# A change to a kernel

A Trainium2 kernel in raw Bass. Each change is traced through the code before it is run; then its result is given, and at the end why.

## The inputs

From the reference program:

~~~python
kernel_name = 'mk_adj_seq_d2_adj_r2_86c053'
~~~

The reference program's inputs, by name, type and shape:

~~~text
x: float32 [4096, 128]
adj: int32 [4096, 4096]
L0_gnn_w_qkv: float32 [128, 384]
L0_gnn_w_proj: float32 [128, 128]
L0_gnn_b_proj: float32 [128]
L0_gnn_w1: float32 [128, 512]
L0_gnn_b1: float32 [512]
L0_gnn_w2: float32 [512, 128]
L0_gnn_b2: float32 [128]
L0_gnn_g1: float32 [128]
L0_gnn_be1: float32 [128]
L0_gnn_g2: float32 [128]
L0_gnn_be2: float32 [128]
L1_gnn_w_qkv: float32 [128, 384]
L1_gnn_w_proj: float32 [128, 128]
L1_gnn_b_proj: float32 [128]
L1_gnn_w1: float32 [128, 512]
L1_gnn_b1: float32 [512]
L1_gnn_w2: float32 [512, 128]
L1_gnn_b2: float32 [128]
L1_gnn_g1: float32 [128]
L1_gnn_be1: float32 [128]
L1_gnn_g2: float32 [128]
L1_gnn_be2: float32 [128]
~~~

## The kernel

This version passes the check below. Parts that the changes do not touch are left out, as marked.

~~~python
from contextlib import ExitStack
import concourse.bass as bass
from concourse import mybir
ALU = mybir.AluOpType
ACT = mybir.ActivationFunctionType
AXIS = mybir.AxisListType
F32 = mybir.dt.float32
F32R = mybir.dt.float32r
BF16 = mybir.dt.bfloat16
I32 = mybir.dt.int32
U32 = mybir.dt.uint32
P = 128
N = 4096
HEADS, HD = 8, 16
PAIRS = HEADS // 2
FF = 512
LAYERS = 2
EPS = 1e-5
SCALE = HD ** -0.5
MASKED = -(2.0 ** 100)
FAR = 69.0
LOWEST = -3e38
TILE = 512
NB = N // TILE
NS = TILE // P
MT = N // P
CHUNK = 512
NC = N // CHUNK
KROWS = 3 * HD
BROWS = KROWS + 2
VW = HD + 1
A_BANKS = 3
P_SLOTS = 4
Q_SLOTS = 3
M_SLOTS = 6
N_SLOTS = 8
ADJ_SLOTS = 4
LAG = 2
LEAD = 16
PASSES = NB * 2
UNITS = NS * NC * 4
JOBS, JOB_AT = [], {}
def _turn(p):
    for pair in (p % 2 * 2, p % 2 * 2 + 1):
        JOB_AT["turn", p // 2, pair] = len(JOBS)
        JOBS.append(("turn", p, 0, 0, pair))
for _p in range(PASSES):
    for _u in range(UNITS):
        if _p > 0 and _u == 4:
            _turn(_p - 1)
        _q, _mb, _j = _u // (4 * NC), _u // 4 % NC, _u % 4
        JOB_AT["score", _p, _q, _mb, _j] = len(JOBS)
        JOBS.append(("score", _p, _q, _mb, _j))
_turn(PASSES - 1)
NJ = len(JOBS)
FIRST_JOBS = UNITS + 2 + LEAD
STEPS = PASSES * MT
def jobs_before(t):
    p, r = t // MT, t % MT
    return min(FIRST_JOBS + p * (UNITS + 2) + 4 * r + min(r, 2), NJ)
def step_of_job(j):
    return (j - FIRST_JOBS) * MT / (UNITS + 2)
def visit_jobs(v):
    p, q, mb = v // (NS * NC), v // NC % NS, v % NC
    return JOB_AT["score", p, q, mb, 0], JOB_AT["score", p, q, mb, 3]
C_QK, C_V, C_PROJ, C_W1, C_W2 = 0, 1024, 1152, 1280, 1792
C_BP, C_B2, C_G1, C_BE1, C_G2, C_BE2, C_B1 = 2304, 2432, 2560, 2561, 2562, 2563, 2564
WCOLS = 2568
S_Q, S_K, S_ONES = 0, 1, 2
def gnn_kernel(nc, x, adj, adj_t, weights, signs, ident, ident_f, out):
    ctx = ExitStack()
    with ctx:
        def sb(name, shape, dt):
            return ctx.enter_context(nc.sbuf_tensor(name, shape, dt))
        def sem(name):
            return ctx.enter_context(nc.semaphore(name))
        q_dram = nc.dram_tensor("q_dram", (NB, P, PAIRS, TILE), F32, kind="Internal").ap()
        m01_dram = nc.dram_tensor("m01_dram", (NB * MT, P, TILE), I32, kind="Internal").ap()
        mn_dram = nc.dram_tensor("mn_dram", (NB * NS * NC, P, CHUNK), BF16, kind="Internal").ap()
        mt_dram = nc.dram_tensor("mt_dram", (NB * MT, P, TILE), BF16, kind="Internal").ap()
        o_dram = nc.dram_tensor("attn_dram", (NB, P, 2, TILE), F32, kind="Internal").ap()
        idb = sb("idb", [P, P], BF16)
        idf = sb("idf", [P, P], F32)
# ... lines 84 to 88 left out
        q_t = sb("q_t", [P, Q_SLOTS, PAIRS, TILE], F32R)
        v_sb = sb("v_sb", [P, MT * HEADS * VW + 16], F32)
        v_rows = v_sb[:, 0:MT * HEADS * VW].rearrange("p (t h d) -> p t h d", t=MT, d=VW)
        adj_in = sb("adj_in", [P, ADJ_SLOTS, CHUNK], I32)
        mask01 = sb("mask01", [P, M_SLOTS, TILE], I32)
        mask_n = sb("mask_n", [P, N_SLOTS, CHUNK], BF16)
        spill = sb("spill", [P, A_BANKS, TILE], BF16)
        pmax = sb("pmax", [P, 2, NS * 4, NC], F32)
        neg = sb("neg", [P, NS * 4], F32)
        neg_hi = sb("neg_hi", [P, NS * 4], F32)
        stage = sb("stage", [P, NS * 2, P], F32)
        o_sb = sb("o_sb", [P, 2, TILE], F32)
        arena = sb("arena", [P, P_SLOTS * 4 * TILE + MT * TILE // 2], F32)
        p_buf = arena[:, 0:P_SLOTS * 4 * TILE].rearrange("p (s j c) -> p s j c", s=P_SLOTS, j=4)
        mask_t = arena[:, P_SLOTS * 4 * TILE:].bitcast(BF16).rearrange("p (s c) -> p s c", s=MT)
        at = [0]
        def carve(cols):
            a = arena[:, at[0]:at[0] + cols]
            at[0] += cols
            return a
# ... lines 109 to 127 left out
        PS = ctx.enter_context(nc.psum_tensor("PS", [P, 8, TILE], F32))
        ps_b, ps_o, ps_a = PS[:, 0:4, :], PS[:, 4, :], PS[:, 5:8, :]
        loaded, w_here, x_copied, set_up, phase_end = (
            sem("loaded"), sem("w_here"), sem("x_copied"), sem("set_up"), sem("phase_end"))
# ... lines 132 to 136 left out
        q_stored = [sem("q_stored_0"), sem("q_stored_1")]
        q_loaded = [sem(f"q_loaded_{i}") for i in range(Q_SLOTS)]
        adj_loaded = [sem(f"adj_loaded_{i}") for i in range(ADJ_SLOTS)]
        mn_stored = [sem(f"mn_stored_{i}") for i in range(N_SLOTS)]
        mn_loaded = [sem(f"mn_loaded_{i}") for i in range(N_SLOTS)]
        adjt_loaded = [sem(f"adjt_loaded_{i}") for i in range(M_SLOTS)]
        n_made, mask01_made, t_made, p_masked = sem("n_made"), sem("mask01_made"), sem("t_made"), sem("p_masked")
        m01_stored, mt_stored = [sem(f"m01_stored_{i}") for i in range(M_SLOTS)], sem("mt_stored")
        mt_loaded = [sem(f"mt_loaded_{i}") for i in range(4)]
        a_scored, a_done, neg_ready = sem("a_scored"), sem("a_done"), sem("neg_ready")
        half_added = sem("half_added")
        b_scored, b_exped, pv_done, o_kept = sem("b_scored"), sem("b_exped"), sem("pv_done"), sem("o_kept")
        o_stored = [sem("o_stored_0"), sem("o_stored_1")]
        o_loaded, o_turned, attn_ready = sem("o_loaded"), sem("o_turned"), sem("attn_ready")
        attn_turned, attn_kept, proj_ready = sem("attn_turned"), sem("attn_kept"), sem("proj_ready")
        hid_ready, gelu_done, ff_ready, x3_ready, out_stored = (
            sem("hid_ready"), sem("gelu_done"), sem("ff_ready"), sem("x3_ready"), sem("out_stored"))
        def phase_barrier(eng, n):
            eng.drain().then_inc(phase_end, 1)
            eng.wait_ge(phase_end, 5 * n)
        NV = PASSES * NS * NC
        def visit_step(v):
            return step_of_job(visit_jobs(v)[0])
        def tile_of(v):
            return v // (2 * NS * NC) * NS * NC + v % (NS * NC)
        def rows_made(L, v):
            return L == 0 and v // (NS * NC) % 2 == 0
        ROWS_MADE = [sum(rows_made(0, u) for u in range(v)) for v in range(NV + 1)]
        def rows_loads(L, v):
            before = sum(not rows_made(l, u) for l in range(L) for u in range(v % N_SLOTS, NV, N_SLOTS))
            return before + sum(not rows_made(L, u) for u in range(v % N_SLOTS, v + 1, N_SLOTS))
        def rows_stores(v):
            return sum(rows_made(0, u) for u in range(v % N_SLOTS, v + 1, N_SLOTS))
        def pooled(L, t):
            return L > 0 or t // MT % 2 == 1 or t % 2 == 1
        def made(L, t):
            return L == 0 and t // MT % 2 == 0
        POOLED = [[sum(pooled(L, u) for u in range(t)) for t in range(STEPS + 1)] for L in range(LAYERS)]
        MADE = [sum(made(0, u) for u in range(t)) for t in range(STEPS + 1)]
        def masked_before(L, t):
            return sum(POOLED[l][STEPS] for l in range(L)) + POOLED[L][t]
        def fills(L, t):
            return sum(len(range(t % M_SLOTS, STEPS, M_SLOTS)) for _ in range(L)) + t // M_SLOTS + 1
        def stores(t):
            return sum(made(0, u) for u in range(t % M_SLOTS, t + 1, M_SLOTS))
        NTT = NB * MT
        block = ctx.enter_context(nc.Block())
        @block.sync
        def _(sp):
            sp.dma_start(out.rearrange("(a b) c -> a (b c)", a=P), x.rearrange("(a b) c -> a (b c)", a=P)).then_inc(x_copied, 16)
            def x_rows(g):
                return out[g * TILE:(g + 1) * TILE, :].rearrange("(t p) c -> p t c", p=P)
            def load_adj(v):
                m, i = ROWS_MADE[v], tile_of(v)
                if m >= ADJ_SLOTS:
                    sp.wait_ge(n_made, m - ADJ_SLOTS + 1)
                sp.dma_start(adj_in[:, m % ADJ_SLOTS, :],
                             adj[i // NC * P:(i // NC + 1) * P, i % NC * CHUNK:(i % NC + 1) * CHUNK]
                             ).then_inc(adj_loaded[m % ADJ_SLOTS], 16)
            def store_rows(v):
                slot = v % N_SLOTS
                sp.wait_ge(n_made, ROWS_MADE[v + 1])
                sp.dma_start(mn_dram[tile_of(v)], mask_n[:, slot, :]).then_inc(mn_stored[slot], 16)
            def load_rows(L, v):
                slot, u = v % N_SLOTS, v - N_SLOTS
                if u >= 0:
                    sp.wait_ge(a_done, L * NJ + visit_jobs(u)[1] + 1)
                    if rows_made(L, u):
                        sp.wait_ge(mn_stored[slot], rows_stores(u) * 16)
                if L == 0:
                    u = v - NS * NC
                    sp.wait_ge(mn_stored[u % N_SLOTS], rows_stores(u) * 16)
                sp.dma_start(mask_n[:, slot, :], mn_dram[tile_of(v)]).then_inc(mn_loaded[slot], 16)
            def load_t(L, t):
                nb, s, slot = t // (2 * MT), t % MT, t % M_SLOTS
                if t >= M_SLOTS:
# ... lines 213 to 223 left out
            def store_masks(t):
                nb, s, slot = t // (2 * MT), t % MT, t % M_SLOTS
                sp.wait_ge(mask01_made, MADE[t + 1])
                sp.dma_start(m01_dram[nb * MT + s], mask01[:, slot, :]).then_inc(m01_stored[slot], 16)
                sp.wait_ge(t_made, MADE[t + 1])
                sp.dma_start(mt_dram[nb * MT + s], mask_t[:, s, :]).then_inc(mt_stored, 16)
            def load_added(L, i):
                nb, s = i // MT, i % MT
                if i >= 4:
                    sp.wait_ge(mt_loaded[i % 4], i // 4 * 16)
                if nb > 0:
                    sp.wait_ge(b_scored, L * 2 * STEPS + 2 * ((nb - 1) * 2 * MT + MT + s) + 2)
                sp.dma_start(mask_t[:, s, :], mt_dram[i]).then_inc(mt_loaded[i % 4], 16)
            def load_q(L, nb):
                if nb >= Q_SLOTS:
                    sp.wait_ge(b_scored, L * 2 * STEPS + (nb - Q_SLOTS + 1) * 4 * MT)
                slot = (L * NB + nb) % Q_SLOTS
                sp.dma_start(q_t[:, slot].rearrange("p i c -> p (i c)").bitcast(F32),
                             q_dram[nb].rearrange("p i c -> p (i c)")).then_inc(q_loaded[slot], 16)
            def store_o(L, i):
                gi = L * 2 * NB + i
                sp.wait_ge(o_kept, gi + 1)
                sp.dma_start(o_dram[i // 2, :, i % 2, :], o_sb[:, gi % 2, :]).then_inc(o_stored[gi % 2], 16)
            for L in range(LAYERS):
# ... lines 248 to 265 left out
                order = [(visit_step(v) - N_SLOTS + 1.6, "r", v) for v in range(NV) if not rows_made(L, v)]
                order += [(visit_step(v) - 6.5, "a", v) for v in range(NV) if rows_made(L, v)]
                order += [(visit_step(v) - 1.8, "w", v) for v in range(NV) if rows_made(L, v)]
                order += [(t - M_SLOTS + 2.2, "t", t) for t in range(STEPS)]
                if L == 0:
                    order += [(t - 1, "s", t) for t in range(STEPS) if made(L, t)]
                else:
                    order += [(i // MT * 2 * MT + i % MT - 8, "m", i) for i in range(NTT)]
                for nb in range(NB):
                    order.append((step_of_job(JOB_AT["score", 2 * nb, 0, 0, 0]) - 12, "q", nb))
                for i in range(2 * NB):
                    order.append(((i + 1) * MT + 4, "o", i))
                for _, kind, i in sorted(order):
                    if kind == "r":
                        load_rows(L, i)
                    if kind == "a":
                        load_adj(i)
                    if kind == "w":
                        store_rows(i)
# ... lines 285 to 296 left out
                if L == 0:
                    for slot in range(N_SLOTS):
                        sp.wait_ge(mn_stored[slot], sum(rows_made(0, v) for v in range(slot, NV, N_SLOTS)) * 16)
                    sp.wait_ge(mt_stored, NTT * 16)
                    for slot in range(M_SLOTS):
                        sp.wait_ge(m01_stored[slot], sum(made(0, u) for u in range(slot, STEPS, M_SLOTS)) * 16)
                phase_barrier(sp, 3 * L + 2)
                for g in range(NB + 1):
# ... lines 305 to 319 left out
        def _(pe):
            pe.wait_ge(set_up, 2)
            added = [0]
            def turn_normed(gx):
                pe.wait_ge(xn_ready, gx + 1)
                if gx >= 2:
                    pe.wait_ge(xn_kept, gx - 1)
                for t in range(NS):
                    mm = pe.transpose(PS[:, gx % 2, t * P:(t + 1) * P], xn[:, gx % 2, t, :], idf[:])
                mm.then_inc(xn_turned, 1)
            def project_group(gi, gx):
                pe.wait_ge(xn_kept, gx + 1)
                for i in range(2 * PAIRS):
                    k = gi * 2 * PAIRS + i
                    if k >= 4:
                        pe.wait_ge(qk_kept, k - 3)
                    pe.matmul(PS[:, 2 + i % 4, :], wts[:, C_QK + i * P:C_QK + (i + 1) * P], xn_t[:, gx % 2, :],
                              start=True, stop=True).then_inc(qk_ready, 1)
                if gi >= 2:
                    pe.wait_ge(v_kept, gi - 1)
                for t in range(NS):
                    mm = pe.matmul(PS[:, 6 + gi % 2, t * P:(t + 1) * P], xn_t[:, gx % 2, t * P:(t + 1) * P],
                                   wts[:, C_V:C_PROJ], start=True, stop=True)
                mm.then_inc(v_ready, 1)
            def project(L):
                turn_normed(2 * L * NB)
                for g in range(NB):
                    gi, gx = L * NB + g, 2 * L * NB + g
                    if g + 1 < NB:
                        turn_normed(gx + 1)
                    project_group(gi, gx)
            def a_job(L, j):
                kind, p, q, mb, i = JOBS[j]
                base, gb = L * NJ, L * NB + p // 2
                bank = ps_a[:, j % A_BANKS, :]
                if j >= A_BANKS:
                    pe.wait_ge(a_done, base + j - A_BANKS + 1)
                if kind == "score":
                    if p % 2 == 0 and q == 0 and mb == 0 and i == 0:
                        pe.wait_ge(q_loaded[gb % Q_SLOTS], (gb // Q_SLOTS + 1) * 16)
                    pair, r0 = p % 2 * 2 + i // 2, 64 * (i % 2)
                    pe.matmul(bank, q_t[r0:r0 + KROWS, gb % Q_SLOTS, pair, q * P:(q + 1) * P],
                              k_t[r0:r0 + KROWS, pair, mb * TILE:(mb + 1) * TILE], start=True, stop=True).then_inc(a_scored, 1)
                else:
                    if i % 2 == 0:
                        pe.wait_ge(neg_ready, L * PASSES + p + 1)
                    for t in range(NS):
                        mm = pe.transpose(bank[:, t * P:(t + 1) * P], stage[:, t * 2 + i % 2, :], idf[:])
                    mm.then_inc(a_scored, 1)
            def gather_v(L, t):
                quad, s = t // MT % 2, t % MT
                pe.wait_ge(b_exped, L * 2 * STEPS + 2 * t + 2)
                if pooled(L, t):
                    pe.wait_ge(p_masked, masked_before(L, t + 1))
                if s == 0:
                    done = L * 2 * NB + t // MT
                    if done > 0:
                        pe.wait_ge(o_kept, done)
                for j in range(4):
                    h = 4 * quad + j
                    mm = pe.matmul(ps_o[32 * j:32 * j + 32, :], v_sb[:, (s * HEADS + h) * VW:(s * HEADS + h) * VW + 32],
                                   p_buf[:, t % P_SLOTS, j, :], start=s == 0, stop=s == MT - 1, skip_group_check=True)
                mm.then_inc(pv_done, 1)
            def score_b(L, t, j):
                nb, quad, s = t // (2 * MT), t // MT % 2, t % MT
                r0, pair = 64 * (j % 2), 2 * quad + j // 2
                return pe.matmul(ps_b[:, j, :], k_t[r0:r0 + BROWS, pair, s * P:(s + 1) * P],
                                 q_t[r0:r0 + BROWS, (L * NB + nb) % Q_SLOTS, pair, :],
                                 start=True, stop=j >= 2 and pooled(L, t))
            def add_mask(s, j, part):
                r0 = 64 * part
                return pe.matmul(ps_b[:, j, :], idb[r0:r0 + 64, :], mask_t[r0:r0 + 64, s, :],
                                 start=False, stop=part != j % 2)
            def b_step(L, t):
                nb, quad, s = t // (2 * MT), t // MT % 2, t % MT
                jobs = range(jobs_before(t), jobs_before(t + 1))
                for j in jobs[:2]:
                    a_job(L, j)
                if L == 0:
                    pe.wait_ge(t_made, nb * MT + s + 1)
                else:
                    pe.wait_ge(mt_loaded[s % 4], (nb * MT + s) // 4 * 16 + 16)
                if t > 0:
                    pe.wait_ge(b_exped, L * 2 * STEPS + 2 * t - 1)
                if s == 0:
                    pe.wait_ge(a_done, L * NJ + JOB_AT["turn", nb, 2 * quad + 1] + 1)
                score_b(L, t, 0), score_b(L, t, 1)
                if len(jobs) >= 4:
                    add_mask(s, 0, 0), add_mask(s, 1, 1).then_inc(half_added, 1)
                    added[0] += 1
                    if t > 0:
                        pe.wait_ge(b_exped, L * 2 * STEPS + 2 * t)
                    score_b(L, t, 2), score_b(L, t, 3)
                    pe.wait_ge(half_added, added[0])
                    if pooled(L, t):
                        add_mask(s, 1, 0), add_mask(s, 0, 1).then_inc(b_scored, 2)
                        for j in jobs[2:]:
                            a_job(L, j)
                    else:
                        add_mask(s, 1, 0), add_mask(s, 0, 1).then_inc(b_scored, 1)
                        add_mask(s, 2, 0), add_mask(s, 3, 1).then_inc(half_added, 1)
                        added[0] += 1
                        for j in jobs[2:]:
                            a_job(L, j)
                        pe.wait_ge(half_added, added[0])
                        add_mask(s, 3, 0), add_mask(s, 2, 1).then_inc(b_scored, 1)
                else:
                    for j in range(2):
                        mm = pe.matmul(ps_b[:, j, :], idb[:], mask_t[:, s, :], start=False, stop=True)
                    mm.then_inc(b_scored, 1)
                    for j in jobs[2:]:
                        a_job(L, j)
                    if t > 0:
                        pe.wait_ge(b_exped, L * 2 * STEPS + 2 * t)
                    score_b(L, t, 2)
                    mm = score_b(L, t, 3)
                    if not pooled(L, t):
                        for j in range(2, 4):
                            mm = pe.matmul(ps_b[:, j, :], idb[:], mask_t[:, s, :], start=False, stop=True)
                    mm.then_inc(b_scored, 1)
                if t >= LAG:
                    gather_v(L, t - LAG)
            def attend(L):
                for j in range(FIRST_JOBS):
                    a_job(L, j)
                for t in range(STEPS):
                    b_step(L, t)
                for t in range(STEPS - LAG, STEPS):
                    gather_v(L, t)
            def turn_o(gi):
                pe.wait_ge(o_loaded, (gi + 1) * 16)
                if gi > 0:
                    pe.wait_ge(attn_kept, gi)
                    pe.wait_ge(x3_ready, gi - 1 if gi > 1 else 0)
                for t in range(NS):
                    for half in range(2):
                        i = 2 * t + half
                        mm = pe.transpose(PS[:, 1 + i // 4, (i % 4) * P:(i % 4 + 1) * P],
                                          o_in[:, half, t * P:(t + 1) * P], idf[:])
                mm.then_inc(o_turned, 1)
            def turn_attn(gi):
                pe.wait_ge(attn_ready, gi + 1)
                for t in range(NS):
                    mm = pe.transpose(PS[:, 1, t * P:(t + 1) * P], attn[:, t * P:(t + 1) * P], idf[:])
                mm.then_inc(attn_turned, 1)
            def project_attn(gi):
                pe.wait_ge(attn_kept, gi + 1)
                for t in range(NS):
                    mm = pe.matmul(PS[:, 2, t * P:(t + 1) * P], attn_t[:, t * P:(t + 1) * P],
                                   wts[:, C_PROJ:C_W1], start=True, stop=True)
                mm.then_inc(proj_ready, 1)
            def turn_normed_2(gx):
                pe.wait_ge(xn_ready, gx + 1)
                pe.wait_ge(xn_kept, gx)
                for t in range(NS):
                    mm = pe.transpose(PS[:, 0, t * P:(t + 1) * P], xn[:, gx % 2, t, :], idf[:])
                mm.then_inc(xn_turned, 1)
            def hidden(gi, gx, f):
                if f == 0:
                    pe.wait_ge(xn_kept, gx + 1)
                if gi > 0:
                    pe.wait_ge(gelu_done, gi * 4 - 3 + f)
                pe.matmul(PS[:, 4 + f, :], wts[:, C_W1 + f * P:C_W1 + (f + 1) * P], xn_t[:, gx % 2, :],
                          start=True, stop=True).then_inc(hid_ready, 1)
            def second_layer(gi):
                pe.wait_ge(gelu_done, gi * 4 + 4)
                if gi > 0:
                    pe.wait_ge(x3_ready, gi)
                for t in range(NS):
                    for f in range(4):
                        mm = pe.matmul(PS[:, 3, t * P:(t + 1) * P], g_t[:, f, t * P:(t + 1) * P],
                                       wts[:, C_W2 + f * P:C_W2 + (f + 1) * P], start=f == 0, stop=f == 3)
                mm.then_inc(ff_ready, 1)
            def feed_forward(L):
                turn_o(L * NB)
# ... lines 495 to 518 left out
        def _(act):
            act.dma_start(idb[:], ident).then_inc(loaded, 16)
            act.dma_start(idf[:], ident_f).then_inc(loaded, 16)
            act.dma_start(sgn[:], signs).then_inc(loaded, 16)
            act.wait_ge(loaded, 48)
            act.drain().then_inc(set_up, 1)
            def keep_normed(gx, bank, scale_col, bias_col):
                act.wait_ge(xn_turned, gx + 1)
                nc.scalar.activation(xn_t[:, gx % 2, :], PS[:, bank, :], ACT.Identity, bias=wts[:, bias_col:bias_col + 1],
                                     scale=wts[:, scale_col:scale_col + 1]).then_inc(xn_kept, 1)
            def round_qk(gi):
                for i in range(2 * PAIRS):
                    k = gi * 2 * PAIRS + i
                    act.wait_ge(qk_ready, k + 1)
                    if k >= 4:
                        act.wait_ge(qk_kept, k - 3)
                    dst = t1[:, i % 4, :].bitcast(F32R)
                    if i < PAIRS:
                        nc.scalar.activation(dst, PS[:, 2 + i % 4, :], ACT.Copy).then_inc(t1_ready, 1)
                    else:
                        nc.scalar.activation(dst, PS[:, 2 + i % 4, :], ACT.Identity, bias=sgn[:, S_ONES:S_ONES + 1],
                                             scale=1.0).then_inc(t1_ready, 1)
            def keep_v(gi, g):
                act.wait_ge(v_ready, gi + 1)
                nc.scalar.activation(
                    v_rows[:, g * NS:(g + 1) * NS, :, 0:HD],
                    PS[:, 6 + gi % 2, :].rearrange("p (t h d) -> p t h d", t=NS, d=HD), ACT.Copy).then_inc(v_kept, 1)
            def project(L):
                keep_normed(2 * L * NB, 0, C_G1, C_BE1)
                for g in range(NB):
                    gi, gx = L * NB + g, 2 * L * NB + g
                    if g + 1 < NB:
                        if g >= 1:
                            act.wait_ge(v_ready, gi)
                        keep_normed(gx + 1, (gx + 1) % 2, C_G1, C_BE1)
                    round_qk(gi)
                    keep_v(gi, g)
            def exp_pair(L, t, half):
                k = L * 2 * STEPS + 2 * t + half
                act.wait_ge(b_scored, k + 1)
                if half == 0 and t >= P_SLOTS:
                    act.wait_ge(pv_done, L * STEPS + t - P_SLOTS + 1)
                nc.scalar.activation(p_buf[:, t % P_SLOTS, 2 * half:2 * half + 2, :], ps_b[:, 2 * half:2 * half + 2, :],
                                     ACT.Exp, scale=SCALE).then_inc(b_exped, 1)
            def keep_o(L, i):
                gi = L * 2 * NB + i
                act.wait_ge(pv_done, L * STEPS + (i + 1) * MT)
                if gi >= 2:
                    act.wait_ge(o_stored[gi % 2], gi // 2 * 16)
                nc.scalar.copy(o_sb[:, gi % 2, :], ps_o[:, :]).then_inc(o_kept, 1)
            def mask_rows(v):
                m, slot, u = ROWS_MADE[v], v % N_SLOTS, v - N_SLOTS
                act.wait_ge(adj_loaded[m % ADJ_SLOTS], (m // ADJ_SLOTS + 1) * 16)
                if u >= 0:
                    act.wait_ge(a_done, visit_jobs(u)[1] + 1)
                    if rows_made(0, u):
                        act.wait_ge(mn_stored[slot], rows_stores(u) * 16)
                nc.scalar.activation(mask_n[:, slot, :], adj_in[:, m % ADJ_SLOTS, :].bitcast(U32), ACT.Exp,
                                     bias=far[:], scale=MASKED).then_inc(n_made, 1)
            def attend(L):
                visits = [v for v in range(NV) if rows_made(L, v)]
                made = 0
                while made < len(visits) and visit_step(visits[made]) < 3:
                    mask_rows(visits[made])
                    made += 1
                for t in range(STEPS):
                    exp_pair(L, t, 0)
                    if t > LAG and t % MT == LAG:
                        keep_o(L, t // MT - 1)
                    exp_pair(L, t, 1)
                    while made < len(visits) and visit_step(visits[made]) - 3 < t + 1:
                        mask_rows(visits[made])
                        made += 1
                keep_o(L, 2 * NB - 1)
            def keep_attn(gi):
                act.wait_ge(attn_turned, gi + 1)
                if gi > 0:
                    act.wait_ge(proj_ready, gi)
                nc.scalar.copy(attn_t, PS[:, 1, :]).then_inc(attn_kept, 1)
            def gelu(gi, f):
                if f == 0 and gi > 0:
                    act.wait_ge(ff_ready, gi)
                act.wait_ge(hid_ready, gi * 4 + f + 1)
                nc.scalar.activation(g_t[:, f, :], PS[:, 4 + f, :], ACT.Gelu_apprx_tanh,
                                     bias=wts[:, C_B1 + f:C_B1 + f + 1]).then_inc(gelu_done, 1)
            def feed_forward(L):
                keep_attn(L * NB)
                for g in range(NB):
                    gi, gx = L * NB + g, (2 * L + 1) * NB + g
                    keep_normed(gx, 0, C_G2, C_BE2)
                    for f in range(3):
                        gelu(gi, f)
                    if g + 1 < NB:
                        keep_attn(gi + 1)
                    gelu(gi, 3)
            for L in range(LAYERS):
                act.wait_ge(w_here, 16 * (L + 1))
                project(L)
                phase_barrier(act, 3 * L + 1)
                attend(L)
                phase_barrier(act, 3 * L + 2)
                feed_forward(L)
                phase_barrier(act, 3 * L + 3)
        @block.vector
        def _(dve):
            dve.memset(minus_half[:], -0.5)
            dve.memset(stage[:], 0.0)
            dve.memset(far[:], FAR)
            dve.memset(v_sb[:], 0.0)
            dve.drain()
            dve.memset(v_rows[:, :, :, HD:VW], 1.0)
            dve.drain().then_inc(set_up, 1)
            def norm_stats(src, gx):
                for t in range(NS):
                    dve.bn_stats(stats[:, t, :], src[:, t, :])
                dve.drain()
                for t in range(NS):
                    last = dve.bn_aggr(mv[:, gx % 2, t, :], stats[:, t, :])
                last.then_inc(var_ready, 1)
                dve.drain()
            def norm_rows(src, gx):
                dve.wait_ge(rstd_ready, gx + 1)
                if gx >= 2:
                    dve.wait_ge(xn_turned, gx - 1)
                for t in range(NS):
                    last = dve.tensor_scalar(xn[:, gx % 2, t, :], src[:, t, :], mv[:, gx % 2, t, 0:1],
                                             rstd[:, gx % 2, t:t + 1], ALU.subtract, ALU.mult)
                last.then_inc(xn_ready, 1)
            def split_qk(gi, g):
                for i in range(2 * PAIRS):
                    k = gi * 2 * PAIRS + i
                    dve.wait_ge(t1_ready, k + 1)
                    if i < PAIRS:
                        if i == 0 and gi >= 2:
                            dve.wait_ge(q_stored[g % 2], gi // 2 * 16)
                        dst, col = q_out[:, g % 2, i, :].bitcast(F32R), S_Q
                    else:
                        dst, col = k_t[:, i - PAIRS, g * TILE:(g + 1) * TILE], S_K
                    dve.scalar_tensor_tensor(dst, t1[:, i % 4, :], sgn[:, col:col + 1], PS[:, 2 + i % 4, :],
                                             ALU.mult, ALU.add).then_inc(qk_kept, 1)
            def project(L):
                gx0 = 2 * L * NB
                dve.wait_ge(x_loaded[gx0 % 2], (gx0 // 2 + 1) * 16)
                norm_stats(xt[:, gx0 % 2], gx0)
                for g in range(NB):
                    gi, gx = L * NB + g, gx0 + g
                    norm_rows(xt[:, gx % 2], gx)
                    if g + 1 < NB:
                        dve.wait_ge(x_loaded[(gx + 1) % 2], ((gx + 1) // 2 + 1) * 16)
                        norm_stats(xt[:, (gx + 1) % 2], gx + 1)
                    if g >= 1:
                        split_qk(gi - 1, g - 1)
                split_qk(L * NB + NB - 1, NB - 1)
            def take_max(L, j):
                _, p, q, mb, i = JOBS[j]
                v = (p * NS + q) * NC + mb
                if i == 0:
                    if rows_made(L, v):
                        dve.wait_ge(n_made, ROWS_MADE[v + 1])
                    else:
                        dve.wait_ge(mn_loaded[v % N_SLOTS], rows_loads(L, v) * 16)
                dve.wait_ge(a_scored, L * NJ + j + 1)
                dve.tensor_tensor_reduce(spill[:, j % A_BANKS, :], ps_a[:, j % A_BANKS, :], mask_n[:, v % N_SLOTS, :],
                                         1.0, LOWEST, ALU.subtract, ALU.max,
                                         pmax[:, p % 2, q * 4 + i, mb:mb + 1]).then_inc(a_done, 1)
            def split_neg(p):
                dve.drain()
                dve.tensor_reduce(neg[:], pmax[:, p % 2], AXIS.X, ALU.max, negate=True)
                dve.drain()
                dve.tensor_copy(neg_hi[:].bitcast(F32R), neg[:])
                dve.drain()
                rows = stage[:].rearrange("p g (a c) -> p g a c", a=2)
                hi, lo = rows[:, :, :, KROWS:KROWS + 1], rows[:, :, :, KROWS + 1:KROWS + 2]
                dve.tensor_copy(hi, neg_hi[:].rearrange("p (g a c) -> p g a c", a=2, c=1))
                dve.tensor_tensor(lo, neg[:].rearrange("p (g a c) -> p g a c", a=2, c=1),
                                  neg_hi[:].rearrange("p (g a c) -> p g a c", a=2, c=1), ALU.subtract)
                dve.drain().then_inc(neg_ready, 1)
            def add_neg(L, j):
                _, p, _, _, pair = JOBS[j]
                dve.wait_ge(a_scored, L * NJ + j + 1)
                rows = q_t[:, (L * NB + p // 2) % Q_SLOTS, pair, :]
                dve.tensor_tensor(rows, ps_a[:, j % A_BANKS, :], rows.bitcast(F32), ALU.add).then_inc(a_done, 1)
            def attend(L):
                for j in range(NJ):
                    if JOBS[j][0] == "score":
                        take_max(L, j)
                        if JOBS[j][2:] == (NS - 1, NC - 1, 3):
                            split_neg(JOBS[j][1])
                    else:
                        add_neg(L, j)
            x2v = x2.rearrange("p (t c) -> p t c", t=NS)
            def row_bias(col):
                return wts[:, col:col + P].rearrange("p (a c) -> p a c", a=1).broadcast_to([P, NS, P])
            def normalise(gi):
                dve.wait_ge(o_turned, gi + 1)
                rows = PS[:, 1:3, :].rearrange("p b (g d) -> p (b g) d", d=32)
                sums = rsum.rearrange("p (g d) -> p g d", d=1)
                dve.reciprocal(sums, rows[:, :, HD:HD + 1])
                dve.drain()
                if gi > 0:
                    dve.wait_ge(attn_turned, gi)
                dve.tensor_tensor(attn.rearrange("p (g d) -> p g d", d=HD), rows[:, :, 0:HD],
                                  sums.broadcast_to([P, NS * HEADS, HD]), ALU.mult).then_inc(attn_ready, 1)
            def first_half(gi, gx):
                normalise(gi)
                dve.wait_ge(x_loaded[gx % 2], (gx // 2 + 1) * 16)
                dve.tensor_tensor(x2v, xt[:, gx % 2], row_bias(C_BP), ALU.add)
                dve.drain()
                dve.wait_ge(proj_ready, gi + 1)
                dve.tensor_tensor(x2, PS[:, 2, :], x2, ALU.add)
                dve.drain()
                norm_stats(x2v, gx)
                norm_rows(x2v, gx)
            def add_output_bias():
                dve.tensor_tensor(x2_b.rearrange("p (t c) -> p t c", t=NS), x2v, row_bias(C_B2), ALU.add)
                dve.drain()
            def second_half(gi):
                dve.wait_ge(ff_ready, gi + 1)
                if gi > 0:
                    dve.wait_ge(out_stored, gi * 16)
                dve.tensor_tensor(x3, PS[:, 3, :], x2_b, ALU.add).then_inc(x3_ready, 1)
                dve.drain()
            def feed_forward(L):
                first_half(L * NB, (2 * L + 1) * NB)
                add_output_bias()
                for g in range(NB - 1):
                    first_half(L * NB + g + 1, (2 * L + 1) * NB + g + 1)
                    second_half(L * NB + g)
                    add_output_bias()
                second_half(L * NB + NB - 1)
# ... lines 749 to 757 left out
        def _(pool):
            pool.wait_ge(set_up, 2)
            def rstds(gx0):
                for g in range(NB):
                    gx = gx0 + g
                    pool.wait_ge(var_ready, gx + 1)
                    pool.tensor_scalar(ve, mv[:, gx % 2, :, 1], EPS, None, ALU.add)
                    pool.drain()
                    if gx >= 2:
                        pool.wait_ge(xn_ready, gx - 1)
                    pool.tensor_tensor(rstd[:, gx % 2, :], ve, minus_half[:], ALU.pow).then_inc(rstd_ready, 1)
                    pool.drain()
            def make_masks(t):
                nb, s, slot = t // (2 * MT), t % MT, t % M_SLOTS
                m = mask01[:, slot, :]
                pool.wait_ge(adjt_loaded[slot], fills(0, t) * 16)
                pool.tensor_scalar(m, m.bitcast(U32), 1.0, 0.0, ALU.min, ALU.max).then_inc(mask01_made, 1)
                if nb > 0:
                    pool.wait_ge(b_scored, 2 * (t - MT) + 2)
                    if s == 0:
                        pool.wait_ge(mt_stored, nb * MT * 16)
                pool.wait_ge(mask01_made, MADE[t + 1])
                pool.tensor_scalar(mask_t[:, s, :], m, -MASKED, MASKED, ALU.mult, ALU.add).then_inc(t_made, 1)
            def mask_pair(L, t):
                pool.wait_ge(b_exped, L * 2 * STEPS + 2 * t + 2)
                if made(L, t):
                    pool.wait_ge(mask01_made, MADE[t + 1])
                else:
                    pool.wait_ge(adjt_loaded[t % M_SLOTS], fills(L, t) * 16)
                p = p_buf[:, t % P_SLOTS, 2:4, :].bitcast(I32)
                m = mask01[:, t % M_SLOTS, :].rearrange("p (a c) -> p a c", a=1).broadcast_to([P, 2, TILE])
                pool.tensor_tensor(p, p, m, ALU.mult).then_inc(p_masked, 1)
            def masks(L):
                for t in range(-2, STEPS):
                    if t + 2 < STEPS and made(L, t + 2):
                        make_masks(t + 2)
                    if t >= 0 and pooled(L, t):
                        mask_pair(L, t)
            for L in range(LAYERS):
                rstds(2 * L * NB)
                phase_barrier(pool, 3 * L + 1)
                masks(L)
                phase_barrier(pool, 3 * L + 2)
                rstds((2 * L + 1) * NB)
                phase_barrier(pool, 3 * L + 3)
def kernel(**inputs):
# ... lines 804 to 809 left out
    def give(name, a):
        a = np.ascontiguousarray(a)
        arrays[f"in_{name}"] = a
        aps[name] = nc.dram_tensor(f"in_{name}", a.shape, mybir.dt.from_np(a.dtype), kind="ExternalInput").ap()
        return aps[name]
# ... lines 815 to 846 left out
    out = nc.dram_tensor("out_dram", (N, P), F32, kind="ExternalOutput").ap()
# ... lines 848 to 851 left out
~~~

## The check

Each version is built for the chip and then run in the instruction-level simulator with its race detector on. The run must end, and the outputs must be finite and agree with the reference within bounds. A version can fail by a data race, a semaphore race, a deadlock, NaN or inf, wrong values, a read of memory that it has not written, or a refusal by the build. The simulator fills memory that was never written with NaN and refuses most reads of bytes that still belong to an earlier tile.

## Change 1, to the kernel above

~~~diff
--- before.py
+++ after.py
@@ -39,30 +39,26 @@
 LEAD = 16
 PASSES = NB * 2
 UNITS = NS * NC * 4
-JOBS, JOB_AT = [], {}
-def _turn(p):
-    for pair in (p % 2 * 2, p % 2 * 2 + 1):
-        JOB_AT["turn", p // 2, pair] = len(JOBS)
-        JOBS.append(("turn", p, 0, 0, pair))
-for _p in range(PASSES):
-    for _u in range(UNITS):
-        if _p > 0 and _u == 4:
-            _turn(_p - 1)
-        _q, _mb, _j = _u // (4 * NC), _u // 4 % NC, _u % 4
-        JOB_AT["score", _p, _q, _mb, _j] = len(JOBS)
-        JOBS.append(("score", _p, _q, _mb, _j))
-_turn(PASSES - 1)
-NJ = len(JOBS)
-FIRST_JOBS = UNITS + 2 + LEAD
+NSC = PASSES * UNITS
+FIRST = UNITS + LEAD
 STEPS = PASSES * MT
-def jobs_before(t):
-    p, r = t // MT, t % MT
-    return min(FIRST_JOBS + p * (UNITS + 2) + 4 * r + min(r, 2), NJ)
-def step_of_job(j):
-    return (j - FIRST_JOBS) * MT / (UNITS + 2)
-def visit_jobs(v):
-    p, q, mb = v // (NS * NC), v // NC % NS, v % NC
-    return JOB_AT["score", p, q, mb, 0], JOB_AT["score", p, q, mb, 3]
+JOBS, SCORE_JOB, TURNS, STEP_JOBS = [], [], [], []
+def scores_before(t):
+    return min(FIRST + 4 * t, NSC)
+for _t in range(-(FIRST // 4), STEPS):
+    _j = len(JOBS)
+    for _n in range(scores_before(_t), scores_before(_t + 1)):
+        SCORE_JOB.append(len(JOBS))
+        JOBS.append(("score", _n))
+    if (_t + 3) % MT < 2 and -3 <= _t < STEPS - 3:
+        TURNS.append(_t)
+        JOBS.append(("turn", len(TURNS) - 1))
+    if _t == -1:
+        FIRST_JOBS = len(JOBS)
+    if _t >= 0:
+        STEP_JOBS.append(range(_j, len(JOBS)))
+def step_of_score(n):
+    return (n - FIRST) / 4
 C_QK, C_V, C_PROJ, C_W1, C_W2 = 0, 1024, 1152, 1280, 1792
 C_BP, C_B2, C_G1, C_BE1, C_G2, C_BE2, C_B1 = 2304, 2432, 2560, 2561, 2562, 2563, 2564
 WCOLS = 2568
@@ -95,8 +91,8 @@
         spill = sb("spill", [P, A_BANKS, TILE], BF16)
         pmax = sb("pmax", [P, 2, NS * 4, NC], F32)
         neg = sb("neg", [P, NS * 4], F32)
-        neg_hi = sb("neg_hi", [P, NS * 4], F32)
-        stage = sb("stage", [P, NS * 2, P], F32)
+        idr = sb("idr", [P, P], F32R)
+        stage = sb("stage", [P, NS * 2, P], F32R)
         o_sb = sb("o_sb", [P, 2, TILE], F32)
         arena = sb("arena", [P, P_SLOTS * 4 * TILE + MT * TILE // 2], F32)
         p_buf = arena[:, 0:P_SLOTS * 4 * TILE].rearrange("p (s j c) -> p s j c", s=P_SLOTS, j=4)
@@ -143,7 +139,9 @@
         n_made, mask01_made, t_made, p_masked = sem("n_made"), sem("mask01_made"), sem("t_made"), sem("p_masked")
         m01_stored, mt_stored = [sem(f"m01_stored_{i}") for i in range(M_SLOTS)], sem("mt_stored")
         mt_loaded = [sem(f"mt_loaded_{i}") for i in range(4)]
-        a_scored, a_done, neg_ready = sem("a_scored"), sem("a_done"), sem("neg_ready")
+        a_scored, a_done = sem("a_scored"), sem("a_done")
+        neg_reduced, neg_rounded, neg_ready = sem("neg_reduced"), sem("neg_rounded"), sem("neg_ready")
+        turned, q_ready = sem("turned"), sem("q_ready")
         half_added = sem("half_added")
         b_scored, b_exped, pv_done, o_kept = sem("b_scored"), sem("b_exped"), sem("pv_done"), sem("o_kept")
         o_stored = [sem("o_stored_0"), sem("o_stored_1")]
@@ -156,7 +154,7 @@
             eng.wait_ge(phase_end, 5 * n)
         NV = PASSES * NS * NC
         def visit_step(v):
-            return step_of_job(visit_jobs(v)[0])
+            return step_of_score(4 * v)
         def tile_of(v):
             return v // (2 * NS * NC) * NS * NC + v % (NS * NC)
         def rows_made(L, v):
@@ -200,7 +198,7 @@
             def load_rows(L, v):
                 slot, u = v % N_SLOTS, v - N_SLOTS
                 if u >= 0:
-                    sp.wait_ge(a_done, L * NJ + visit_jobs(u)[1] + 1)
+                    sp.wait_ge(a_done, L * NSC + 4 * u + 4)
                     if rows_made(L, u):
                         sp.wait_ge(mn_stored[slot], rows_stores(u) * 16)
                 if L == 0:
@@ -272,7 +270,7 @@
                 else:
                     order += [(i // MT * 2 * MT + i % MT - 8, "m", i) for i in range(NTT)]
                 for nb in range(NB):
-                    order.append((step_of_job(JOB_AT["score", 2 * nb, 0, 0, 0]) - 12, "q", nb))
+                    order.append((step_of_score(2 * nb * UNITS) - 12, "q", nb))
                 for i in range(2 * NB):
                     order.append(((i + 1) * MT + 4, "o", i))
                 for _, kind, i in sorted(order):
@@ -349,23 +347,31 @@
                         turn_normed(gx + 1)
                     project_group(gi, gx)
             def a_job(L, j):
-                kind, p, q, mb, i = JOBS[j]
-                base, gb = L * NJ, L * NB + p // 2
+                kind, n = JOBS[j]
                 bank = ps_a[:, j % A_BANKS, :]
                 if j >= A_BANKS:
-                    pe.wait_ge(a_done, base + j - A_BANKS + 1)
+                    was, m = JOBS[j - A_BANKS]
+                    if was == "score":
+                        pe.wait_ge(a_done, L * NSC + m + 1)
+                    else:
+                        pe.wait_ge(q_ready, L * 2 * PASSES + m + 1)
                 if kind == "score":
-                    if p % 2 == 0 and q == 0 and mb == 0 and i == 0:
+                    p, q, mb, i = n // UNITS, n // (4 * NC) % NS, n // 4 % NC, n % 4
+                    gb = L * NB + p // 2
+                    if p % 2 == 0 and n % UNITS == 0:
                         pe.wait_ge(q_loaded[gb % Q_SLOTS], (gb // Q_SLOTS + 1) * 16)
                     pair, r0 = p % 2 * 2 + i // 2, 64 * (i % 2)
                     pe.matmul(bank, q_t[r0:r0 + KROWS, gb % Q_SLOTS, pair, q * P:(q + 1) * P],
                               k_t[r0:r0 + KROWS, pair, mb * TILE:(mb + 1) * TILE], start=True, stop=True).then_inc(a_scored, 1)
                 else:
-                    if i % 2 == 0:
-                        pe.wait_ge(neg_ready, L * PASSES + p + 1)
+                    p = n // 2
+                    pe.wait_ge(neg_ready, L * PASSES + p + 1)
+                    pe.matmul(bank, idr[:], q_t[:, (L * NB + p // 2) % Q_SLOTS, p % 2 * 2 + n % 2, :],
+                              start=True, stop=False)
                     for t in range(NS):
-                        mm = pe.transpose(bank[:, t * P:(t + 1) * P], stage[:, t * 2 + i % 2, :], idf[:])
-                    mm.then_inc(a_scored, 1)
+                        mm = pe.matmul(bank[:, t * P:(t + 1) * P], stage[:, t * 2 + n % 2, :], idr[:],
+                                       start=False, stop=t == NS - 1)
+                    mm.then_inc(turned, 1)
             def gather_v(L, t):
                 quad, s = t // MT % 2, t % MT
                 pe.wait_ge(b_exped, L * 2 * STEPS + 2 * t + 2)
@@ -392,7 +398,7 @@
                                  start=False, stop=part != j % 2)
             def b_step(L, t):
                 nb, quad, s = t // (2 * MT), t // MT % 2, t % MT
-                jobs = range(jobs_before(t), jobs_before(t + 1))
+                jobs = STEP_JOBS[t]
                 for j in jobs[:2]:
                     a_job(L, j)
                 if L == 0:
@@ -402,7 +408,7 @@
                 if t > 0:
                     pe.wait_ge(b_exped, L * 2 * STEPS + 2 * t - 1)
                 if s == 0:
-                    pe.wait_ge(a_done, L * NJ + JOB_AT["turn", nb, 2 * quad + 1] + 1)
+                    pe.wait_ge(q_ready, L * 2 * PASSES + 2 * (t // MT) + 2)
                 score_b(L, t, 0), score_b(L, t, 1)
                 if len(jobs) >= 4:
                     add_mask(s, 0, 0), add_mask(s, 1, 1).then_inc(half_added, 1)
@@ -570,22 +576,31 @@
                 m, slot, u = ROWS_MADE[v], v % N_SLOTS, v - N_SLOTS
                 act.wait_ge(adj_loaded[m % ADJ_SLOTS], (m // ADJ_SLOTS + 1) * 16)
                 if u >= 0:
-                    act.wait_ge(a_done, visit_jobs(u)[1] + 1)
+                    act.wait_ge(a_done, 4 * u + 4)
                     if rows_made(0, u):
                         act.wait_ge(mn_stored[slot], rows_stores(u) * 16)
                 nc.scalar.activation(mask_n[:, slot, :], adj_in[:, m % ADJ_SLOTS, :].bitcast(U32), ACT.Exp,
                                      bias=far[:], scale=MASKED).then_inc(n_made, 1)
+            def keep_q(L, n):
+                act.wait_ge(turned, L * 2 * PASSES + n + 1)
+                j = JOBS.index(("turn", n))
+                nc.scalar.activation(q_t[:, (L * NB + n // 4) % Q_SLOTS, n % 4, :], ps_a[:, j % A_BANKS, :],
+                                     ACT.Copy).then_inc(q_ready, 1)
             def attend(L):
                 visits = [v for v in range(NV) if rows_made(L, v)]
                 made = 0
                 while made < len(visits) and visit_step(visits[made]) < 3:
                     mask_rows(visits[made])
                     made += 1
+                keep_q(L, 0)
+                keep_q(L, 1)
                 for t in range(STEPS):
-                    exp_pair(L, t, 0)
                     if t > LAG and t % MT == LAG:
                         keep_o(L, t // MT - 1)
+                    exp_pair(L, t, 0)
                     exp_pair(L, t, 1)
+                    if t in TURNS:
+                        keep_q(L, TURNS.index(t))
                     while made < len(visits) and visit_step(visits[made]) - 3 < t + 1:
                         mask_rows(visits[made])
                         made += 1
@@ -621,8 +636,10 @@
                 phase_barrier(act, 3 * L + 3)
         @block.vector
         def _(dve):
+            dve.wait_ge(loaded, 48)
+            dve.tensor_copy(idr[:], idf[:])
             dve.memset(minus_half[:], -0.5)
-            dve.memset(stage[:], 0.0)
+            dve.memset(stage[:].bitcast(F32), 0.0)
             dve.memset(far[:], FAR)
             dve.memset(v_sb[:], 0.0)
             dve.drain()
@@ -669,43 +686,44 @@
                     if g >= 1:
                         split_qk(gi - 1, g - 1)
                 split_qk(L * NB + NB - 1, NB - 1)
-            def take_max(L, j):
-                _, p, q, mb, i = JOBS[j]
-                v = (p * NS + q) * NC + mb
+            def take_max(L, n):
+                p, q, mb, i = n // UNITS, n // (4 * NC) % NS, n // 4 % NC, n % 4
+                v, bank = n // 4, SCORE_JOB[n] % A_BANKS
                 if i == 0:
                     if rows_made(L, v):
                         dve.wait_ge(n_made, ROWS_MADE[v + 1])
                     else:
                         dve.wait_ge(mn_loaded[v % N_SLOTS], rows_loads(L, v) * 16)
-                dve.wait_ge(a_scored, L * NJ + j + 1)
-                dve.tensor_tensor_reduce(spill[:, j % A_BANKS, :], ps_a[:, j % A_BANKS, :], mask_n[:, v % N_SLOTS, :],
+                dve.wait_ge(a_scored, L * NSC + n + 1)
+                dve.tensor_tensor_reduce(spill[:, bank, :], ps_a[:, bank, :], mask_n[:, v % N_SLOTS, :],
                                          1.0, LOWEST, ALU.subtract, ALU.max,
                                          pmax[:, p % 2, q * 4 + i, mb:mb + 1]).then_inc(a_done, 1)
-            def split_neg(p):
-                dve.drain()
-                dve.tensor_reduce(neg[:], pmax[:, p % 2], AXIS.X, ALU.max, negate=True)
-                dve.drain()
-                dve.tensor_copy(neg_hi[:].bitcast(F32R), neg[:])
-                dve.drain()
-                rows = stage[:].rearrange("p g (a c) -> p g a c", a=2)
-                hi, lo = rows[:, :, :, KROWS:KROWS + 1], rows[:, :, :, KROWS + 1:KROWS + 2]
-                dve.tensor_copy(hi, neg_hi[:].rearrange("p (g a c) -> p g a c", a=2, c=1))
-                dve.tensor_tensor(lo, neg[:].rearrange("p (g a c) -> p g a c", a=2, c=1),
-                                  neg_hi[:].rearrange("p (g a c) -> p g a c", a=2, c=1), ALU.subtract)
-                dve.drain().then_inc(neg_ready, 1)
-            def add_neg(L, j):
-                _, p, _, _, pair = JOBS[j]
-                dve.wait_ge(a_scored, L * NJ + j + 1)
-                rows = q_t[:, (L * NB + p // 2) % Q_SLOTS, pair, :]
-                dve.tensor_tensor(rows, ps_a[:, j % A_BANKS, :], rows.bitcast(F32), ALU.add).then_inc(a_done, 1)
+            rows = stage[:].rearrange("p g (a c) -> p g a c", a=2)
+            hi, lo = rows[:, :, :, KROWS:KROWS + 1], rows[:, :, :, KROWS + 1:KROWS + 2]
+            neg4 = neg[:].rearrange("p (g a c) -> p g a c", a=2, c=1)
+            def reduce_max(L, p):
+                dve.wait_ge(a_done, L * NSC + (p + 1) * UNITS)
+                dve.tensor_reduce(neg[:], pmax[:, p % 2], AXIS.X, ALU.max, negate=True).then_inc(neg_reduced, 1)
+            def round_neg(L, p):
+                dve.wait_ge(neg_reduced, L * PASSES + p + 1)
+                dve.wait_ge(turned, (L * PASSES + p) * 2)
+                dve.tensor_copy(hi, neg4).then_inc(neg_rounded, 1)
+            def rest_of_neg(L, p):
+                dve.wait_ge(neg_rounded, L * PASSES + p + 1)
+                dve.tensor_tensor(lo, neg4, hi.bitcast(F32), ALU.subtract).then_inc(neg_ready, 1)
             def attend(L):
-                for j in range(NJ):
-                    if JOBS[j][0] == "score":
-                        take_max(L, j)
-                        if JOBS[j][2:] == (NS - 1, NC - 1, 3):
-                            split_neg(JOBS[j][1])
-                    else:
-                        add_neg(L, j)
+                for n in range(NSC):
+                    take_max(L, n)
+                    if n >= UNITS:
+                        if n % UNITS == 0:
+                            reduce_max(L, n // UNITS - 1)
+                        if n % UNITS == 1:
+                            round_neg(L, n // UNITS - 1)
+                        if n % UNITS == 2:
+                            rest_of_neg(L, n // UNITS - 1)
+                reduce_max(L, PASSES - 1)
+                round_neg(L, PASSES - 1)
+                rest_of_neg(L, PASSES - 1)
             x2v = x2.rearrange("p (t c) -> p t c", t=NS)
             def row_bias(col):
                 return wts[:, col:col + P].rearrange("p (a c) -> p a c", a=1).broadcast_to([P, NS, P])
~~~

### Trace

1. The diff, in order.
- Job tables: `JOBS`, `SCORE_JOB`, `TURNS`, `STEP_JOBS`, `FIRST_JOBS`, `step_of_score` replace `JOB_AT`, `NJ`, `jobs_before`, `visit_jobs`.
- SBUF: `neg_hi` goes, `idr` [P,P] F32R comes, `stage` becomes F32R.
- Semaphores `neg_reduced`, `neg_rounded`, `turned`, `q_ready` are added; `a_done` and `a_scored` count scores only.
- SP: `load_rows` wait and sort keys.
- PE `a_job`: bank wait by job kind; a turn is now five accumulating matmuls on banks 5 to 7. `b_step` takes `STEP_JOBS[t]` and waits on `q_ready`.
- ACT: `mask_rows` wait, new `keep_q`, `keep_o` ahead of `exp_pair`.
- DVE: `idr` copy, `stage` memset through F32, `take_max(L, n)`, `split_neg` cut into three without drains, `add_neg` removed.

2. Job tables. UNITS=128, NSC=2048, FIRST=144, STEPS=512. `scores_before(-36)` = 0, so scores begin at 0. Turns fall at t=-3,-2, 29,30, ... 477,478, which is 32 = 2*PASSES. Turn 0 has index 136, scores 136..139 take 137..140, turn 1 has 141, scores 140..143 take 142..145; `FIRST_JOBS` = 146. Scores run out at t=476 (144+4*476=2048), so `STEP_JOBS[476]` is empty and 477, 478 hold one turn each. The `else` branch of `b_step` takes these.

3. Banks. Does every bank reuse wait for its reader? Job 139 waits on job 136, a turn: `q_ready` >= 1. Job 142 waits on job 139, score 138: `a_done` >= 139. `take_max` reads `SCORE_JOB[n] % A_BANKS`, and `keep_q` uses `JOBS.index(("turn", n)) % 3`, the same index PE uses. For L=1 the bases are 2048 and 32, the exact counts of one layer. `spill` by bank: where j-3 is a turn, the write at j-6 was waited for before that turn was issued. Each semaphore here has one incrementing engine, in order.

4. Does a turn ever wait for maxima not yet reachable? Turn pass p sits at t=32p-3, after scores up to 144+4(32p-2) = 128p+136. `rest_of_neg(p)` comes after `take_max` of n=128(p+1)+2 = 128p+130, already issued. For p=15 the clamp gives 2048 and the three calls follow the loop. `take_max` at 128(p+1) needs rows of visit 32(p+1), whose `visit_step` is 32p-4: `mask_rows` makes it after exp of step 32p-7, or `load_rows` has key 32p-10.4. Both precede the turn.

5. ACT cycle. Before the step loop ACT makes the 32 rows with visit_step<3 (the last wants `a_done` >= 96), then `keep_q(L, 0)` and `keep_q(L, 1)`; PE reaches both turns inside FIRST_JOBS. At t=29 (pooled) PE does scores, both `b_scored`, two scores, then turn 2. In step 30 the first two scores wait on older scores; the third waits on `q_ready` of turn 2, which ACT gives after `exp_pair(29, 1)`, already fed. Turn 3 in step 30 (unpooled in layer 0) comes before the second `b_scored`, but it waits only on `a_done` and `neg_ready`. Its bank is wanted again by the third score of step 31, when step 30 is fully scored. At t=32, `q_ready` >= 4 is met. At t=477 the turn comes first and needs only DVE. At t=480 `q_ready` >= 32 is the final count.

6. SP queue. `load_rows(0, 32)` has key -10.4 and waits `a_done` >= 100 and the store of row 24, key -13.8; adjacency loads to visit 31 have keys up to -11.5. Generally "r" of v is v-42.4 and "w" of v-8 is v-45.8. Load q of nb=3 has key 144 and waits `b_scored` 128, from step 63; its first score is in step 156. Closed, apart from `load_t`, whose lines are partly left out.

7. `keep_o` moved. At t=34 it waits for `pv_done` 32, issued by `gather_v(31)` in step 33, which needs only exp of step 31 and its mask. PE's `gather_v(32)` in step 34 waits `o_kept`. No reverse dependency exists on exp of 34.

8. DVE without drains. `reduce_max` waits `a_done` >= L*2048+(p+1)*128, covering all writes of `pmax[:, p % 2]`; the score already taken from pass p+1 uses the other half. `round_neg` waits `neg_reduced`; `rest_of_neg` waits `neg_rounded`, covering its read of `hi`. PE reads of `stage` for pass p-1 are covered by `turned` >= (L*16+p)*2, and `lo` follows it. `neg` is rewritten 128 scores later, after `a_scored` waits that follow PE's `neg_ready` wait. The Trainium skill warns in its VectorE page that same-engine read after write needs a semaphore; each such pair has one.

9. `q_t`. `keep_q` writes all rows of pair n%4 in slot (L*8+n//4)%3. The turn read `p % 2 * 2 + n % 2` equals n%4. Scores of that pass finished before `neg_ready`; the next pass reads the other two pairs or another slot. `score_b` waits `q_ready`, and `load_q` waits `b_scored` of the whole block. The DMA landing was waited for by PE's `q_loaded`, which precedes `turned`.

10. Values. The first matmul gives q times identity. `stage` as stationary times `idr` gives stage transposed, as before: group t*2+pair, half a, columns 48 and 49. `hi` is rounded by its F32R write; `lo` = neg - hi is rounded too, as the old add did on its write into `q_t`. q was already rounded through `q_out` F32R. Every product is with 0 or 1, so nothing is lost beyond the old rounding.

11. PSUM flags. Is the sub-range accumulation sound? `start=True` covers all 512 columns, setting all bits; four `start=False` matmuls each add to 128 columns. The PSUM page of the Trainium skill describes accumulation column by column where the bit is set, and a clear of the whole bank by the first. No other group shares the bank. Only t=3 carries `stop=True`; the skill gives that flag no hardware effect. Whether the group bookkeeping is per bank or per range is not shown; this remains a risk, but no printed line makes it a refusal.

12. Setup. DVE waits `loaded` >= 48, the full total of three DMAs, before copying `idf`; `set_up` follows a drain, and PE waits for 2. `idr` and `stage` are thus written first. The F32 memset of an F32R buffer writes zeros; `q_t` is likewise filled through F32, though by DMA, so a rounding check on memset is a second small doubt.

13. Space, in bytes per partition. q_t 24576, v_sb 17472, adj_in 8192, mask01 12288, mask_n 8192, spill 3072, pmax 1024, neg 64, stage 4096, o_sb 4096, arena 65536, idb and idf 768, idr 512 make 149888. The declarations of k_t and wts are left out; their indexing suggests about 65536 and 10272, so about 225700 plus small buffers against 229376. The growth is 512-64=448. The exact total cannot be formed, but the printed growth is small. Removed names have no remaining printed use.

14. Weighing. No certain fault was found. The riskiest new access is `keep_q` overwriting `q_t` and reading a bank shared with scores; `act.wait_ge(turned, ...)` and PE's `q_ready` waits close it. The remaining doubt is the check's view of the partial-range group and of the memset. The forecast is a pass.

Verdict before the run: it passes the check (chance of passing: 79 in 100).

### Result

The version passed the check. It also gave the right result on a Trainium2 chip.

## Why change 1 passed

A near version deadlocked:

~~~text
DeadlockException: Deadlock detected!
simulate(): machine quiescent with 15 timeline(s) still parked — deadlock:
  Core 0: PL waits for ACT, ACT waits for PE, PE waits for DVE, DVE waits for PL.
  Core 0: PL is stuck at I-56530 (EventSemaphore, just before kernel.py:807): b_exped (Sem172) is 1018 and must be >= 1020. ACT I-40394 (Activation, kernel.py:567) would add 1, but comes 1 instruction after I-40393, where ACT is stuck; 1029 more instructions would add to it.
[cut]
~~~

From that version to this one:

~~~diff
--- before.py
+++ after.py
@@ -51,5 +51,5 @@
         SCORE_JOB.append(len(JOBS))
         JOBS.append(("score", _n))
-    if (_t + 3) % MT < 2 and _t >= -3:
+    if (_t + 3) % MT < 2 and -3 <= _t < STEPS - 3:
         TURNS.append(_t)
         JOBS.append(("turn", len(TURNS) - 1))
~~~

The risky place is the tail of the job list, because a turn waits on a count that DVE raises only once per pass. `-3 <= _t < STEPS - 3` stops the turns at steps 477 and 478, giving 32, which is 2 * PASSES. Turns 30 and 31 want `neg_ready` >= 16 in layer 0, and the calls after the loop, ending in `rest_of_neg(L, PASSES - 1)`, bring exactly 16.

Without the upper bound, `(_t + 3) % MT < 2` also holds at 509 and 510. Turn 32 then has p = 16 and waits for `neg_ready` >= 17, while DVE has finished its layer-0 work at 16. In step 509 that turn is the only job, so `for j in jobs[:2]` issues it before `score_b`. Both increments of `b_scored` for the step are missing, and ACT stops in `exp_pair(L, 509, 0)`.

`b_exped` therefore stays at 2 * 509 = 1018. Pool, in `mask_pair`, needs 2 * 509 + 2 = 1020, the printed pair. A layer pair gives 2048 increments in all: 1018 done, the named one, and 1029 more, as printed. DVE waits for Pool, likely in `phase_barrier`, which closes the cycle. The rule comes from the code: each turn needs a maximum that some pass produces. The message confirms it.

The trace in hindsight. The forecast was right. Step 2 decided it by listing the turns up to 477 and 478 and matching 32 to 2 * PASSES; steps 4 and 5 showed that the last `neg_ready` and `q_ready` counts are reached. The numbers of steps 2 to 9 recount correctly. Step 13 sets "about 225700 plus small buffers against 229376"; 229376 is the active size, while the SBUF page gives about 208 KiB (about 212992 bytes) usable after the descriptor scratch. The estimate exceeds that, yet the build accepted the kernel. The disagreement cannot be resolved from the print. The pass settles the doubts of steps 11 and 12 about the partial-range group and the memset. Step 6 left `load_t` open.

To carry over. When a schedule is rebuilt from a periodic condition over steps, list its last hits as well as its first, and match their number to the increments that the producer makes for the semaphore each one waits on.
